# A change to a kernel

A Trainium2 kernel in raw Bass for eight cores. Each change is traced through the code before it is run; then its result is given, and at the end why.

## The inputs

From the reference program:

~~~python
kernel_name = 'mk_adj_preln_d4_adj_r2_31f38f'
~~~

The reference program's inputs, by name, type and shape, before any split over the cores:

~~~text
x: float32 [8, 1024, 64]
adj: float32 [1024, 1024]
L0_gnn_H: float32 [1024, 64]
L0_gnn_W: float32 [64, 64]
L0_gnn_W_ind: float32 [64, 64]
L0_gnn_a_node: float32 [64]
L0_gnn_a_gn: float32 [64]
L0_gnn_a_ge: float32 [64]
L0_gnn_fcW: float32 [64, 128]
L0_gnn_fcb: float32 [128]
L0_gnn_av: float32 [128]
L1_gnn_intervention_value: float32 [1, 64]
L1_gnn_W1: float32 [64, 128]
L1_gnn_b1: float32 [64]
L1_gnn_W2: float32 [64, 64]
L1_gnn_b2: float32 [64]
L2_gnn_Wh: float32 [8, 64, 128]
L2_gnn_bh: float32 [8, 128]
L2_gnn_W_out: float32 [1024, 64]
L2_gnn_b_out: float32 [64]
L3_gnn_W: float32 [64, 64]
~~~

## The kernel

This version passes the check below. Parts that the changes do not touch are left out, as marked.

~~~python
from contextlib import ExitStack
import numpy as np
import concourse.bass as bass
from concourse import mybir
B, N, F = 8, 1024, 64
E = 64
P = 128
T = N // P
TT = T // 2
HALF = N // 2
HEADS, HID = 8, 128
EPS = 1e-5
# ... lines 13 to 32 left out
X, XY = mybir.AxisListType.X, mybir.AxisListType.XY
W0_COLS = dict(proj=258, w_dup=F, node=F, gn=F, ge=F, h_t=N, h_nat=T * E, fc=2 * P, av=P, fcb=1)
W0_FIRST = 258 + 4 * F
W1_COLS = dict(w1a=P, w1b=P, w2=P, w2t=P, w3t=P, b1=1, b2=1, b2_row=F, iv=F, b_out=F,
               wh_t=HEADS * P, wh=HEADS * HID, w_out=HEADS * F, bh=HEADS)
class Steps:
    def __init__(self, eng, sem):
        self.eng, self.sem, self.n = eng, sem, 0
# ... lines 41 to 51 left out
def paired_tile(t):
    at = t % 2 * HALF + t // 2 * P
# ... lines 54 to 56 left out
def gnn_stack(nc, x, adj_t, adj_n, w0, w1, out):
    life = ExitStack()
    in_use = []
    def sb(name, shape, dt=fp32, scope=life):
        return scope.enter_context(nc.sbuf_tensor(name, shape, dt))
# ... lines 62 to 64 left out
    def sems(prefix, names):
        return {n: sem(f"{prefix}_{n}") for n in names.split()}
# ... lines 67 to 70 left out
    with life:
        ps = life.enter_context(nc.psum_tensor("ps", [P, 8, HALF], fp32))
        bank = [ps[:, i, :] for i in range(8)]
        xs = sb("xs", [P, T, F])
        hn = sb("hn", [P, T, F])
        hT = sb("hT", [P, HALF])
        ln_six, ln_two, ln_std = sb("ln_six", [P, T, 6]), sb("ln_two", [P, T, 2]), sb("ln_std", [P, T])
        ident = sb("ident", [P, P])
# ... lines 79 to 82 left out
        dinvT = sb("dinvT", [P, HALF])
# ... lines 84 to 87 left out
        adjT = sb("adjT", [P, T, N])
        r2 = sb("r2", [P, T, F])
        Gbd = sb("Gbd", [P, HEADS, P])
        nmax = sb("nmax", [P, GROUPS])
        zT = sb("zT", [P, HALF])
# ... lines 93 to 102 left out
        LN = "added stats var centred rooted inverse normal transposed ready"
        def ln_vector(eng, s, adds=None, between=None, to=xs, hn=hn):
# ... lines 105 to 107 left out
            for t in range(T):
                nc.vector.bn_stats(ln_six[:, t, :], to[:, t, :]).then_inc(s["stats"], 1)
            eng.wait_ge(s["stats"], T)
# ... lines 111 to 123 left out
                t = slice(a * TT, (a + 1) * TT)
                nc.vector.scalar_tensor_tensor(hn[:, t, :], hn[:, t, :], 0.0,
                                               ln_std[:, t].unsqueeze(2).to_broadcast([P, TT, F]), ALU.max, ALU.mult)\
                    .then_inc(s["normal"], 1)
        def ln_scalar(eng, s):
            eng.wait_ge(s["var"], T)
            nc.scalar.activation(ln_std[:, :], ln_two[:, :, 1], ACT.Sqrt, bias=eps_col[:, :])\
                .then_inc(s["rooted"], 1)
        def transpose_pair(dst, src, tt):
            return nc.tensor.transpose(dst[:, tt * P:(tt + 1) * P],
                                       src[:, 2 * tt:2 * tt + 2, :].rearrange("p a f -> p (a f)"), ident[:, :])
        def transpose_pairs(dst, src):
            for tt in range(TT):
                mm = transpose_pair(dst, src, tt)
            return mm
        def transpose_back(dst, src):
            for tt in range(TT):
                mm = nc.tensor.transpose(dst[:, tt * P:(tt + 1) * P], src[:, tt * P:(tt + 1) * P], ident[:, :])
            return mm
        def ln_tensor(eng, s, b, hn=hn):
            for tt in range(TT):
                if tt % 2 == 0:
                    eng.wait_ge(s["normal"], tt // 2 + 1)
                mm = transpose_pair(bank[b], hn, tt)
            mm.then_inc(s["transposed"], 1)
        def ln_transposed(eng, s, b, hT=hT):
            eng.wait_ge(s["transposed"], 1)
            nc.scalar.activation(hT[:, :], bank[b], ACT.Copy).then_inc(s["ready"], 1)
        def other_entries(eng, junk, q, done):
            if q % 4 >= 2:
# ... lines 154 to 159 stand in the diff
                                      start=q == 0, stop=q == T - 1)
            return mm
        l0 = ExitStack()
        w0_s = sb("w0_s", [P, sum(W0_COLS.values())], scope=l0)
        c = columns(w0_s, W0_COLS)
        h_nat = c["h_nat"].rearrange("p (t e) -> p t e", t=T)
        tri2 = sb("tri2", [E, 2, E], bf16, scope=l0)
        ones2 = sb("ones2", [E, P], bf16, scope=l0)
        w_prod = sb("w_prod", [P, 2, F], scope=l0)
        w_cols = sb("w_cols", [P, 2], scope=l0)
        s_rep = sb("s_rep", [P, 2, P], scope=l0)
        nav = sb("nav", [P, F], scope=l0)
        MT = sb("MT", [P, N], bf16, scope=l0)
        MX = sb("MX", [P, N], bf16, scope=l0)
        NT = sb("NT", [P, N], scope=l0)
        rank = sb("rank", [P, N], bf16, scope=l0)
        sel = sb("sel", [P, SLOTS, N], bf16, scope=l0)
        MN = sb("MN", [P, T, E], scope=l0)
        NN = sb("NN", [P, T, E], scope=l0)
        ne, none, cnt = (sb(n, [P, T], scope=l0) for n in ("ne", "none", "cnt"))
        valid = sb("valid", [P, T, SLOTS], scope=l0)
        cmax = sb("cmax", [P, 1], scope=l0)
        hW, hWi = sb("hW", [P, T, F], scope=l0), sb("hWi", [P, T, F], scope=l0)
        p_n = sb("p_n", [P, T], scope=l0)
        LG = sb("LG", [P, N], scope=l0)
        amax, namax, asum = (sb(n, [P, 1], scope=l0) for n in ("amax", "namax", "asum"))
        alT = sb("alT", [P, T, P], scope=l0)
        aggx = sb("aggx", [P, F + 2], scope=l0)
        geb, exg, he = (sb(n, [P, F], scope=l0) for n in ("geb", "exg", "he"))
        heT = sb("heT", [P, P], scope=l0)
# ... lines 190 to 201 left out
        acc = sb("acc", [P, T, F], scope=l0)
        rdeg, indT, gT, mixT, cT = (sb(n, [P, HALF], scope=l0) for n in ("rdeg", "indT", "gT", "mixT", "cT"))
        rows_s = sb("rows_s", [P, HALF], scope=l0)
        th = sb("th", [P, 2, 2, HALF], scope=l0)
# ... lines 206 to 210 left out
        k_ = sems("l0", "const zero own_v mask_t count mask_x ranks rank_out slots_chosen weights proj proj_v proj_s s "
                        "alpha_max alpha_exp alpha_inv alpha_t alpha_tv alpha_ts agg agg_out agg_exp he heT_p heT_v edge_z "
                        "tanh se aggx small small_v small_exp wgt gathered diff blended z elu_exp elu weighed acc "
                        "ind rows ind_out cmax_t rows_c rdeg ind_pre ind_tanh")
# ... lines 215 to 223 left out
        with nc.Block() as block:
            @block.sync
            def _(eng):
                eng.dma_start(xs[:, :, :], x).then_inc(x_in, 16)
                eng.dma_start(w0_s[:, 0:W0_FIRST], w0[:, 0:W0_FIRST]).then_inc(w0a_in, 16)
                eng.dma_start(w0_s[:, W0_FIRST:], w0[:, W0_FIRST:]).then_inc(w0_in, 16)
                for i in range(T // CHUNK):
                    s = slice(i * CHUNK, (i + 1) * CHUNK)
                    eng.dma_start(adjT[:, s, :], adj_t[:, s, :]).then_inc(adj_in[i], 16)
                eng.dma_start(w1_s[:, :], w1).then_inc(w1_in, 16)
                for s in (x_in, w0a_in, w0_in, w1_in, *adj_in):
                    eng.wait_ge(s, 16)
            @block.gpsimd
            def _(eng):
                nc.gpsimd.memset(ident[:, :], 0.0).then_inc(k_["zero"], 1)
                nc.gpsimd.memset(tri[:, :], 1.0).then_inc(k_["zero"], 1)
                nc.gpsimd.memset(tri2[:, :, :], 1.0).then_inc(k_["zero"], 1)
                nc.gpsimd.memset(ones2[:, :], 1.0).then_inc(k_["const"], 1)
                nc.gpsimd.memset(eps_col[:, :], EPS).then_inc(k_["const"], 1)
                nc.gpsimd.memset(one_col[:, :], 1.0).then_inc(k_["const"], 1)
                nc.gpsimd.memset(ones[:, :], 1.0).then_inc(k_["const"], 1)
                nc.gpsimd.memset(neg_one[:, :], -1.0).then_inc(k_["const"], 1)
                nc.gpsimd.memset(s_rep[:, :, :], 0.0).then_inc(k_["const"], 1)
                nc.gpsimd.memset(heT[:, :], 0.0).then_inc(k_["const"], 1)
                nc.gpsimd.memset(G2[:, :], 0.0).then_inc(k_["const"], 1)
                nc.gpsimd.memset(bad[:, :], 0.0).then_inc(k_["const"], 1)
                nc.gpsimd.memset(flags[:, :], 0).then_inc(k_["const"], 1)
                eng.wait_ge(k_["zero"], 3)
                eng.affine_select(out=ident[:, :], in_=ident[:, :], compare_op=ALU.not_equal, fill=1.0,
                                  base=0, pattern=[[-1, P]], channel_multiplier=1).then_inc(k_["const"], 1)
                eng.affine_select(out=tri[:, :], in_=tri[:, :], compare_op=ALU.is_ge, fill=0.0,
                                  base=0, pattern=[[1, P]], channel_multiplier=-1).then_inc(k_["const"], 1)
                eng.affine_select(out=tri2[:, :, :], in_=tri2[:, :, :], compare_op=ALU.is_ge, fill=0.0,
                                  base=0, pattern=[[0, 2], [1, E]], channel_multiplier=-1).then_inc(k_["const"], 1)
                for s in adj_in:
                    eng.wait_ge(s, 16)
                eng.dma_start(adj16[:, :, :], adj_n).then_inc(adj16_in, 16)
                eng.wait_ge(k_["wgt"], 2)
                for s in range(T + 2):
                    if s < T:
                        eng.wait_ge(k_["diff"], s + 1)
                        nc.gpsimd.tensor_tensor(dd[:, s % RING, :, :], dd[:, s % RING, :, :],
                                                beta[:, s, :].unsqueeze(2).to_broadcast([P, SLOTS, F]), ALU.mult)\
                            .then_inc(k_["blended"], 1)
                    if s >= 2:
                        i = s - 2
                        eng.wait_ge(k_["elu"], i + 1)
                        nc.gpsimd.tensor_tensor(ee[:, i % RING, :, :], ee[:, i % RING, :, :],
                                                wgt[:, i, :].unsqueeze(2).to_broadcast([P, SLOTS, F]), ALU.mult)\
                            .then_inc(k_["weighed"], 1)
                eng.wait_ge(adj16_in, 16)
            CONSTS = 13
            EARLY = T // 2
            @block.tensor
            def _(eng):
# ... lines 279 to 281 left out
                for h in range(2):
                    s = slice(h * HALF, (h + 1) * HALF)
# ... lines 284 to 294 left out
                eng.wait_ge(k_["mask_x"], 1)
                for h in range(2):
                    s = slice(h * HALF, (h + 1) * HALF)
                    mm = nc.tensor.matmul(bank[6 + h], tri2[:, :, :].rearrange("e a c -> e (a c)"), MX[0:E, s],
                                          start=True, stop=True)
                mm.then_inc(k_["ranks"], 1)
                eng.wait_ge(k_["proj_s"], 3)
                def degrees(t):
                    if t % CHUNK == 0:
                        eng.wait_ge(adj_in[t // CHUNK], 16)
                    for par in range(2):
                        mm = nc.tensor.matmul(bank[3][half(par), :], ones[:, 0:F],
                                              adjT[:, t, par * HALF:(par + 1) * HALF],
                                              start=t == 0, stop=t == T - 1)
                    return mm
                for t in range(EARLY):
                    degrees(t)
                eng.wait_ge(k_["rank_out"], 1)
                eng.wait_ge(k_["alpha_exp"], 1)
                for h in range(2):
                    for j in range(4):
                        mm = nc.tensor.transpose(bank[6 + h][:, j * P:(j + 1) * P],
                                                 LG[:, (4 * h + j) * P:(4 * h + j + 1) * P], ident[:, :])
                    mm.then_inc(k_["alpha_t"], 1)
                for t in range(EARLY, T):
                    mm = degrees(t)
                mm.then_inc(k_["rows"], 1)
                eng.wait_ge(k_["proj_v"], 3)
                eng.wait_ge(k_["alpha_tv"], 1)
                eng.wait_ge(k_["alpha_ts"], 1)
# ... lines 325 to 330 stand in the diff
                nc.tensor.matmul(bank[2][:, 0:P], c["fc"][:, 0:P], heT[:, :], start=True, stop=True)\
                    .then_inc(k_["edge_z"], 1)
                eng.wait_ge(k_["tanh"], 1)
                eng.wait_ge(k_["rows_c"], 1)
# ... lines 335 to 340 stand in the diff
                for j, t in enumerate(tile_order):
                    for k in range(SLOTS):
                        nc.tensor.matmul(sm[:, t, k, :], sel[:, k, j * P:(j + 1) * P], G1[:, F:F + 2],
                                         start=True, stop=False)
                        mm = nc.tensor.matmul(sm[:, t, k, :], sel[:, k, j * P:(j + 1) * P], G2[:, F:F + 2],
                                              start=False, stop=True)
                mm.then_inc(k_["small"], 1)
                for t in range(T):
                    j = tile_order.index(t)
                    if t >= 2:
                        eng.wait_ge(k_["z"], t - 1)
                    for k in range(SLOTS):
                        dst = bank[2 * (t % 2) + k // 5][:, k % 5 * F:(k % 5 + 1) * F]
                        nc.tensor.matmul(dst, sel[:, k, j * P:(j + 1) * P], G1[:, 0:F], start=True, stop=False)
                        mm = nc.tensor.matmul(dst, sel[:, k, j * P:(j + 1) * P], G2[:, 0:F], start=False, stop=True)
                    mm.then_inc(k_["gathered"], 1)
                    mm = adjacency_product(bank[6], hWi, t)
# ... lines 358 to 367 stand in the diff
                eng.wait_ge(k_["const"], CONSTS)
                ln_scalar(eng, ln0)
                nc.scalar.preload_act_table(ACT.Exp)
                ln_transposed(eng, ln0, 4)
                project_out(eng, nc.scalar.copy, 2, k_["proj_s"])
                eng.wait_ge(k_["alpha_max"], 1)
                nc.scalar.activation(LG[:, :], LG[:, :], ACT.Exp, bias=namax[:, :], accum_out=asum[:, :])\
                    .then_inc(k_["alpha_exp"], 1)
                eng.wait_ge(k_["alpha_t"], 2)
                nc.scalar.activation(alT[:, 4:8, :].rearrange("p t e -> p (t e)"), bank[7], ACT.Copy)\
                    .then_inc(k_["alpha_ts"], 1)
                eng.wait_ge(k_["rows"], 1)
                nc.scalar.activation(rows_s[:, :], bank[3], ACT.Copy).then_inc(k_["rows_c"], 1)
                eng.wait_ge(k_["agg_out"], 1)
                nc.scalar.activation(exg[:, :], aggx[:, 0:F], ACT.Exp).then_inc(k_["agg_exp"], 1)
                eng.wait_ge(k_["edge_z"], 1)
                nc.scalar.activation(th_e[:, :], bank[2][:, 0:P], ACT.Tanh, bias=c["fcb"]).then_inc(k_["tanh"], 1)
                eng.wait_ge(k_["small_v"], 1)
                nc.scalar.activation(ex2[:, :, :, :], ex2[:, :, :, :], ACT.Exp).then_inc(k_["small_exp"], 1)
                for t in range(T):
                    eng.wait_ge(k_["z"], t + 1)
                    if t >= RING:
                        eng.wait_ge(k_["acc"], t - RING + 1)
                    nc.scalar.activation(ee[:, t % RING, :, :], zz[:, t % RING, :, :], ACT.Exp, bias=neg_one[:, :])\
                        .then_inc(k_["elu_exp"], 1)
                for par in range(2):
                    eng.wait_ge(k_["ind_pre"], par + 1)
                    nc.scalar.activation(th[:, 0, par, :], bank[(4, 7)[par]], ACT.Tanh, bias=c["fcb"])\
                        .then_inc(k_["ind_tanh"], 1)
                eng.wait_ge(k_["ind_tanh"], 2)
            @block.vector
            def _(eng):
# ... lines 400 to 477 left out
                st.did(nc.vector.tensor_scalar(rdeg[:, :], rows_s[:, :], 1.0, None, ALU.max))
                st.wait()
                nc.vector.reciprocal(rdeg[:, :], rdeg[:, :]).then_inc(k_["rdeg"], 1)
# ... lines 481 to 524 left out
                for s in range(T + 3):
                    if s == T + 1:
                        eng.wait_ge(k_["ind"], 1)
                        eng.wait_ge(k_["rdeg"], 1)
                        nc.vector.tensor_tensor(indT[:, :], bank[6], rdeg[:, :], ALU.mult).then_inc(k_["ind_out"], 1)
# ... lines 530 to 549 left out
                    if s >= 3:
                        i = s - 3
                        eng.wait_ge(k_["weighed"], i + 1)
                        nc.vector.tensor_reduce(acc[:, i, :], ee[:, i % RING, :, :].rearrange("p k f -> p f k"), X,
                                                ALU.add).then_inc(k_["acc"], 1)
# ... lines 555 to 559 left out
                eng.wait_ge(k_["acc"], T)
# ... lines 561 to 563 left out
        with nc.Block() as block:
            def if_more(eng, body):
                need = eng.value_load(flags[0:1, 0:1])
                with eng.If(need > SLOTS):
                    body(eng)
            def more_tensor(eng):
# ... lines 570 to 584 left out
            def more_vector(eng):
# ... lines 586 to 591 left out
                for i in range(E - SLOTS):
# ... lines 593 to 595 left out
                    eng.wait_ge(m_["gathered"], i + 1)
                    st.did(nc.vector.scalar_tensor_tensor(split_col(ex2[:, 0, :, 0]), got[:, :, :, F], -1.0,
                                                          split_col(p_n[:, :]), ALU.mult, ALU.subtract))
                    st.did(nc.vector.tensor_tensor(split_col(ex2[:, 1, :, 0]), got[:, :, :, F + 1],
                                                   split_col(mx[:, :]), ALU.subtract))
                    st.wait()
                    nc.vector.scalar_tensor_tensor(ex2[:, 1, :, 0], ex2[:, 1, :, 0], 0.0, ne[:, :], ALU.min, ALU.mult)\
                        .then_inc(m_["small"], 1)
                    st.did(nc.vector.tensor_scalar(valid[:, :, 0], cnt[:, :], float(k + 1), None, ALU.is_ge))
                    st.did(nc.vector.tensor_tensor(split(d_all), split(hW[:, :, :]), got[:, :, :, 0:F], ALU.subtract))
                    st.wait()
                    eng.wait_ge(m_["exp_small"], i + 1)
                    st.did(nc.vector.tensor_scalar(beta[:, :, 0], ex2[:, 0, :, 0], 1.0, None, ALU.add))
                    st.did(nc.vector.tensor_tensor(wgt[:, :, 0], ex2[:, 1, :, 0], valid[:, :, 0], ALU.mult))
                    st.wait()
                    st.did(nc.vector.reciprocal(beta[:, :, 0], beta[:, :, 0]))
                    st.did(nc.vector.tensor_tensor(zacc[:, :], zacc[:, :], wgt[:, :, 0], ALU.add))
                    st.wait()
                    st.did(nc.vector.tensor_tensor(d_all, d_all, beta[:, :, 0].unsqueeze(2).to_broadcast([P, T, F]),
                                                   ALU.mult))
                    st.wait()
                    for b in range(2):
                        nc.vector.scalar_tensor_tensor(z_all[:, 4 * b:4 * b + 4, :], d_all[:, 4 * b:4 * b + 4, :], 1.0,
                                                       got[:, b, :, 0:F], ALU.add, ALU.add).then_inc(m_["z"], 1)
                    eng.wait_ge(m_["z"], 2 * i + 2)
                    eng.wait_ge(m_["exp_z"], i + 1)
                    st.did(nc.vector.scalar_tensor_tensor(e_all, e_all, 1.0, z_all, ALU.min, ALU.max))
                    st.wait()
                    st.did(nc.vector.tensor_tensor(e_all, e_all, wgt[:, :, 0].unsqueeze(2).to_broadcast([P, T, F]),
                                                   ALU.mult))
# ... lines 626 to 632 stand in the diff
        x_ = sems("mix", "root own g gT_p gT pre tanh odd_n dif dif_tanh mixed back added")
# ... lines 634 to 653 stand in the diff
                nc.scalar.activation(gT[:, :], bank[5], ACT.Copy).then_inc(x_["gT"], 1)
                for par in range(2):
                    eng.wait_ge(x_["pre"], par + 1)
                    nc.scalar.activation(th[:, 1, par, :], bank[2 + par], ACT.Tanh, bias=c["fcb"])\
                        .then_inc(x_["tanh"], 1)
                eng.wait_ge(x_["dif"], 1)
                nc.scalar.activation(cT[:, :], bank[4], ACT.Tanh, scale=0.5).then_inc(x_["dif_tanh"], 1)
                nc.scalar.preload_act_table(ACT.Sqrt)
                nc.scalar.activation(dinvT[:, :], rows_s[:, :], ACT.Sqrt, bias=one_col[:, :]).then_inc(x_["root"], 1)
                eng.wait_ge(x_["root"], 1)
            @block.vector
            def _(eng):
                st = Steps(eng, x_["own"])
                st.did(nc.vector.reciprocal(zacc[:, :], zacc[:, :]))
                st.wait()
                st.did(nc.vector.tensor_tensor(acc[:, :, :], acc[:, :, :], per_feature(zacc), ALU.mult))
                st.wait()
                nc.vector.tensor_scalar(acc[:, :, :], acc[:, :, :], -1.0, None, ALU.add).then_inc(x_["g"], 1)
                for q in range(T // 2):
                    other_entries(eng, odd0, q, x_["odd_n"])
                eng.wait_ge(x_["odd_n"], T // 2)
                eng.wait_ge(x_["gT"], 1)
                st.did(nc.vector.tensor_tensor(indT[:, :], indT[:, :], gT[:, :], ALU.subtract))
                eng.wait_ge(x_["dif_tanh"], 1)
                st.wait()
                st.did(nc.vector.scalar_tensor_tensor(indT[:, :], cT[:, :], -1.0, indT[:, :], ALU.add, ALU.mult))
                st.wait()
                nc.vector.scalar_tensor_tensor(mixT[:, :], indT[:, :], -0.5, gT[:, :], ALU.mult, ALU.add)\
                    .then_inc(x_["mixed"], 1)
                eng.wait_ge(x_["back"], 1)
                nc.vector.tensor_tensor(flat(xs), flat(xs), bank[6], ALU.add).then_inc(x_["added"], 1)
                eng.wait_ge(x_["added"], 1)
                st.wait()
# ... lines 687 to 689 left out
        OT = sb("OT", [P, HEADS, HALF], scope=l2)
# ... lines 691 to 697 left out
        hidT = sb("hidT", [P, HALF], scope=l1)
# ... lines 699 to 705 left out
        gsq = sb("gsq", [P, HALF], scope=l1)
# ... lines 707 to 709 left out
        with nc.Block() as block:
            @block.tensor
            def _(eng):
# ... lines 713 to 718 left out
                wt = w["wh_t"].rearrange("d (h a) -> d h a", h=HEADS)
# ... lines 720 to 730 left out
                for step in range(MAX_STEPS):
# ... lines 732 to 753 left out
                    for q in range(T):
                        for par in range(2):
                            mm = nc.tensor.matmul(bank[1][half(par), :], hn[:, q, :],
                                                  adjT[:, q, par * HALF:(par + 1) * HALF], start=False,
# ... lines 758 to 761 left out
            @block.scalar
            def _(eng):
                ln_scalar(eng, ln1)
                eng.wait_ge(v_["w12"], 1)
                nc.scalar.activation(w12[:, :], bank[5][:, 0:2 * P], ACT.Copy).then_inc(v_["w12_out"], 1)
                ln_transposed(eng, ln1, 4)
                eng.wait_ge(v_["g"], 1)
                nc.scalar.activation(gsq[:, :], bank[7], ACT.Square, accum_out=gsum[:, :]).then_inc(v_["g_sq"], 1)
                eng.wait_ge(v_["zero"], 1)
                for par in range(2):
                    nc.scalar.activation(Gbd[half(par), :, half(par)],
                                         bank[7][half(par), :].rearrange("f (h a) -> f h a", h=HEADS), ACT.Copy)\
                        .then_inc(v_["g_out"], 1)
                eng.wait_ge(v_["far"], 2)
                for step in range(MAX_STEPS):
                    for q in range(3 * step, min(3 * step + 3, T)):
                        for par in range(2):
                            rows = adjT[:, q, par * HALF:(par + 1) * HALF]
                            nc.scalar.activation(adjM[:, q, par * HALF:(par + 1) * HALF]
                                                 .rearrange("p (b t r) -> p b t r", t=TT, b=BLOCKS),
                                                 rows.rearrange("p (t b r) -> p b t r", t=TT, b=BLOCKS), ACT.Identity,
                                                 bias=far_col[:, :], scale=FAR).then_inc(v_["mask"], 1)
                    eng.wait_ge(v_["hid"], step + 1)
                    eng.wait_ge(v_["w12_out"], 3)
                    nc.scalar.activation(hidT[:, :], bank[1], ACT.Relu, bias=(b12 if step else w["b1"])[:, :])\
                        .then_inc(v_["hid_out"], 1)
                eng.wait_ge(v_["mask"], 2 * T)
                eng.wait_ge(v_["rep"], T)
                eng.wait_ge(v_["g_out"], 2)
            @block.gpsimd
            def _(eng):
                nc.gpsimd.memset(far_col[:, :], -FAR).then_inc(v_["far"], 1)
                nc.gpsimd.memset(ones16[:, :], 1.0).then_inc(v_["far"], 1)
                nc.gpsimd.memset(Gbd[:, :, :], 0.0).then_inc(v_["zero"], 1)
                for g in range(T):
                    nc.gpsimd.tensor_copy(rep[:, g, :, :], ident[:, g * ROWS:(g + 1) * ROWS].unsqueeze(1)
                                          .to_broadcast([P, HEADS, ROWS])).then_inc(v_["rep"], 1)
            @block.vector
            def _(eng):
# ... lines 801 to 807 left out
                def neighbours(q):
                    cols = adjT[:, q, :].rearrange("p (a t b r) -> p a b t r", a=2, t=TT, b=BLOCKS)
# ... lines 810 to 851 left out
        Xc, Vc = (adjT[:, 4 * i:4 * i + 4, :].rearrange("p q n -> p (q n)").rearrange("p (b c) -> p b c", b=BLOCKS)
# ... lines 853 to 862 left out
        with nc.Block() as block:
            @block.tensor
            def _(eng):
                def distances(blk):
                    par, o = divmod(blk, OCTS)
                    for q in range(T):
                        quad = q // TT
                        at = blk % 2 * 2 * COLS + quad * 2 * CAP
                        for j in range(4):
                            b0 = 8 * o + 2 * j
                            g0 = q * GROUPS + par * BLOCKS + b0
                            r0 = par * HALF + b0 * ROWS
# ... lines 875 to 908 left out
                def neighbours_turned(v):
# ... lines 910 to 912 left out
                    for i in range(WIDE):
                        mm = nc.tensor.transpose(bank[v][:, i * P:(i + 1) * P], Xc[:, v * WIDE + i, :], ident[:, :])
# ... lines 915 to 942 left out
                def weights_turned(s):
                    for par in range(2):
# ... lines 945 to 950 left out
                        for i in range(WIDE):
                            mm = nc.tensor.transpose(bank[4 + par][:, i * P:(i + 1) * P], Pb[:, s % 2, par, i, :],
                                                     ident[:, :])
# ... lines 954 to 986 left out
            @block.scalar
            def _(eng):
# ... lines 989 to 1044 left out
            @block.vector
            def _(eng):
# ... lines 1047 to 1119 left out
        cat, leaky = sb("cat", [P, 3, HALF], scope=l2), sb("leaky", [P, 4, HALF], scope=l2)
# ... lines 1121 to 1126 left out
        oT = sb("oT", [P, HALF], scope=l2)
        worst = sb("worst", [P, 2], scope=l2)
        badrow = sb("badrow", [1, 1], scope=l2)
        h_ = sems("out", "own cat biased leaky joined z z_out zf z_nat z_natv scores masked own_top top weights turned "
                         "turned_s turned_v values oT back r2 worst bad flags inverse scaled adj")
        ITEMS = 2 * HEADS
        L3 = "own dinv_p z z3 own_term base product scaled back sum stored"
        ln3, c_ = sems("ln3", LN), sems("l3", L3)
# ... lines 1135 to 1151 left out
        def last_vector(eng, ln, s, between=None):
            ln_vector(eng, ln, adds=r2[:, :, :], to=x3, hn=hn3)
# ... lines 1154 to 1181 left out
        block = program.enter_context(nc.Block())
        with ExitStack():
            @block.sync
            def _(eng):
                for i in range(T // CHUNK):
                    s = slice(i * CHUNK, (i + 1) * CHUNK)
                    eng.dma_start(adjT[:, s, :], adj_t[:, s, :]).then_inc(h_["adj"], 16)
                eng.wait_ge(h_["adj"], 16 * (T // CHUNK))
                need["sync"] = flag(eng)
                last_sync(eng, c_)
            @block.tensor
            def _(eng):
# ... lines 1194 to 1214 left out
                def scores(t):
# ... lines 1216 to 1219 left out
                    for h in range(2):
                        mm = nc.tensor.matmul(bank[2 * (t % 2) + h], zf[half(h), paired_tile(t)],
                                              zf[half(h), h * HALF:(h + 1) * HALF], start=True, stop=True)
                    mm.then_inc(h_["scores"], 1)
                def turned(t):
                    eng.wait_ge(h_["weights"], t + 1)
                    if t >= 1:
                        eng.wait_ge(h_["turned_s"], t)
                        eng.wait_ge(h_["turned_v"], t)
                    for j in range(T):
                        mm = nc.tensor.transpose(bank[4 + j // 4][:, j % 4 * P:(j % 4 + 1) * P],
                                                 Po[:, t % 2, j * P:(j + 1) * P], ident[:, :])
                    mm.then_inc(h_["turned"], 1)
                def values(i, js):
                    eng.wait_ge(h_["turned_s"], 4 * i + 4)
                    eng.wait_ge(h_["turned_v"], 4 * i + 4)
                    eng.wait_ge(h_["z_natv"], 1)
                    for j in js:
                        for par in range(2):
                            mm = nc.tensor.matmul(bank[7][half(par), 2 * i * P:2 * (i + 1) * P],
                                                  z_nat[:, tile_order[j], :],
                                                  PTo[:, par, j, 2 * i:2 * i + 2, :].rearrange("p t n -> p (t n)"),
                                                  start=j == 0, stop=j == T - 1)
                    return mm
                scores(0)
                scores(1)
                for t in range(T):
                    if t + 2 < T:
                        scores(t + 2)
                    if t >= 4:
                        at = 2 * (t - 4)
                        values(0, range(at, at + 2))
                    turned(t)
                values(1, range(T)).then_inc(h_["values"], 1)
# ... lines 1254 to 1262 stand in the diff
            def _(eng):
                for i in range(ITEMS):
                    h = i // 2
                    eng.wait_ge(h_["cat"], i + 1)
                    if i >= 3:
                        eng.wait_ge(h_["leaky"], i - 2)
                    nc.scalar.activation(cat[:, i % 3, :], bank[i % 4], ACT.Identity, bias=w["bh"][:, h:h + 1])\
                        .then_inc(h_["biased"], 1)
                eng.wait_ge(h_["z"], 1)
                nc.scalar.activation(zT[:, :], bank[7], ACT.Copy).then_inc(h_["z_out"], 1)
                for par in range(2):
                    nc.scalar.activation(zf[half(par), HALF:N], bank[7][half(1), :], ACT.Copy).then_inc(h_["zf"], 1)
                def weights(t):
                    eng.wait_ge(h_["top"], t + 1)
                    if t >= 2:
                        eng.wait_ge(h_["turned"], t - 1)
                    nc.scalar.activation(Po[:, t % 2, :], U[:, t % 2, :], ACT.Exp, bias=ntop[:, t:t + 1],
                                         accum_out=sum_o[:, t:t + 1]).then_inc(h_["weights"], 1)
                def turned(t):
                    eng.wait_ge(h_["turned"], t + 1)
                    nc.scalar.activation(PTo[:, t % 2, 0:4, t // 2, :], bank[4].rearrange("p (j n) -> p j n", j=4),
                                         ACT.Copy).then_inc(h_["turned_s"], 1)
                weights(0)
                for t in range(T):
                    if t + 1 < T:
                        weights(t + 1)
                    else:
                        nc.scalar.preload_act_table(ACT.Sqrt)
                    turned(t)
                eng.wait_ge(h_["values"], 1)
                nc.scalar.activation(oT[:, :], bank[7], ACT.Copy).then_inc(h_["oT"], 1)
                need["scalar"] = flag(eng)
                last_scalar(eng, ln3)
            @block.vector
            def _(eng):
# ... lines 1298 to 1306 left out
                for par in range(2):
                    nc.vector.tensor_copy(zf[half(par), 0:HALF], zT[half(0), :]).then_inc(h_["zf"], 1)
# ... lines 1309 to 1350 left out
                st.did(nc.vector.tensor_tensor(r2[:, :, :], bank[6].rearrange("p (t f) -> p t f", f=F),
                                               per_feature(sum_o), ALU.mult))
                st.wait()
                st.did(nc.vector.tensor_tensor(r2[:, :, :], r2[:, :, :],
                                               w["b_out"].unsqueeze(1).to_broadcast([P, T, F]), ALU.add))
                st.wait()
                nc.vector.scalar_tensor_tensor(r2[:, :, :], r2[:, :, :], 0.01, r2[:, :, :], ALU.mult, ALU.max)\
                    .then_inc(h_["r2"], 1)
                eng.wait_ge(h_["r2"], 1)
                def asked():
                    need["vector"] = flag(eng)
                last_vector(eng, ln3, c_, between=asked)
# ... lines 1363 to 1370 left out
        catg = sb("catg", [P, HALF], scope=gl)
# ... lines 1372 to 1374 left out
        g_ = sems("any", "own adj hT y y_out scores shifted weights normal turned turned_out sum sum_out cat biased "
                         "leaky z z_out back zg back2 r2")
        ln4, d_ = sems("ln4", LN), sems("l4", L3)
        with ExitStack():
# ... lines 1379 to 1381 left out
            def attend_tensor(eng, i, t, y, keys, rows):
                eng.wait_ge(g_["sum_out"], i)
                for h in range(2):
                    mm = nc.tensor.matmul(bank[h], y[0:F, paired_tile(t)], keys[0:F, h * HALF:(h + 1) * HALF],
# ... lines 1386 to 1388 left out
                for j in range(T):
                    mm = nc.tensor.transpose(bank[2 + j // 4][:, j % 4 * P:(j % 4 + 1) * P], Pg[:, j * P:(j + 1) * P],
                                             ident[:, :])
                mm.then_inc(g_["turned"], 1)
                eng.wait_ge(g_["turned_out"], i + 1)
                for j in range(T):
                    mm = nc.tensor.matmul(bank[4][0:F, 0:P], rows[:, tile_order[j], :], PTg[:, j, :],
# ... lines 1396 to 1422 left out
            def any_sync(eng):
                eng.wait_ge(h_["r2"], 1)
# ... lines 1425 to 1427 left out
            def any_tensor(eng):
                eng.wait_ge(c_["sum"], 1)
                eng.wait_ge(g_["hT"], 2)
                for h in range(HEADS):
                    for a in range(2):
                        n = 2 * h + a
                        eng.wait_ge(g_["y_out"], n)
                        nc.tensor.matmul(bank[5], Gbd[0:F, h, :], hTf[:, a * HALF:(a + 1) * HALF],
# ... lines 1436 to 1442 left out
                for i in range(2 * HEADS):
                    a, h = divmod(i, HEADS)
                    eng.wait_ge(g_["leaky"], i)
                    nc.tensor.matmul(bank[0], wh[0:F, h, :], OTg[:, h, a * HALF:(a + 1) * HALF],
# ... lines 1447 to 1452 left out
                for j in range(T):
                    mm = nc.tensor.transpose(bank[5][:, j * F:(j + 1) * F], yT[:, j * P:(j + 1) * P], ident[0:F, 0:F])
# ... lines 1455 to 1459 left out
                for j in range(T):
                    mm = nc.tensor.transpose(bank[5][:, j * F:(j + 1) * F], og[:, j * P:(j + 1) * P], ident[0:F, 0:F])
                mm.then_inc(g_["back2"], 1)
                eng.wait_ge(g_["r2"], 1)
                last_tensor(eng, ln4, d_)
            def any_scalar(eng):
                eng.wait_ge(c_["sum"], 1)
                nc.scalar.preload_act_table(ACT.Exp)
                for a in range(2):
                    nc.scalar.activation(hTf[:, a * HALF:(a + 1) * HALF], hT[half(a), :], ACT.Copy)\
                        .then_inc(g_["hT"], 1)
                for h in range(HEADS):
                    for a in range(2):
                        eng.wait_ge(g_["y"], 2 * h + a + 1)
                        nc.scalar.activation(yT[:, a * HALF:(a + 1) * HALF], bank[5][0:F, :], ACT.Copy)\
# ... lines 1475 to 1492 left out
            def any_vector(eng):
# ... lines 1494 to 1508 left out
                st.did(nc.vector.tensor_tensor(r2[:, :, :].rearrange("p (t a) f -> p t a f", a=2), in_tiles(bank[5]),
# ... lines 1510 to 1512 left out
                nc.vector.scalar_tensor_tensor(r2[:, :, :], r2[:, :, :], 0.01, r2[:, :, :], ALU.mult, ALU.max)\
                    .then_inc(g_["r2"], 1)
                eng.wait_ge(g_["r2"], 1)
# ... lines 1516 to 1518 left out
            block.sync(lambda eng: if_needed(eng, need["sync"], any_sync))
            block.tensor(lambda eng: if_needed(eng, need["tensor"], any_tensor))
            block.scalar(lambda eng: if_needed(eng, need["scalar"], any_scalar))
            block.vector(lambda eng: if_needed(eng, need["vector"], any_vector))
# ... lines 1523 to 1555 left out
def twice(a, axis=0):
# ... lines 1557 to 1562 left out
def kernel(x, adj, L0_gnn_H, L0_gnn_W, L0_gnn_W_ind, L0_gnn_a_node, L0_gnn_a_gn, L0_gnn_a_ge, L0_gnn_fcW, L0_gnn_fcb,
# ... lines 1564 to 1575 left out
        np.repeat(np.asarray(L0_gnn_av).reshape(P, 1), P, axis=1), np.asarray(L0_gnn_fcb).reshape(P, 1)], 1)
    W1, W2, Wh, Wo = (np.asarray(a) for a in (L1_gnn_W1, L1_gnn_W2, L2_gnn_Wh, L2_gnn_W_out))
    wh_t = twice(np.transpose(Wh, (2, 0, 1)), axis=2).reshape(P, HEADS * P)
    w1 = np.concatenate([
# ... lines 1580 to 1582 left out
        on_all(L2_gnn_b_out), wh_t, twice(np.transpose(Wh, (1, 0, 2)).reshape(F, HEADS * HID)),
# ... lines 1584 to 1591 left out
~~~

## The check

Each version is built for the chip and then run in the instruction-level simulator with its race detector on. The run must end, and the outputs must be finite and agree with the reference within bounds. A version can fail by a data race, a semaphore race, a deadlock, NaN or inf, wrong values, a read of memory that it has not written, or a refusal by the build. The simulator fills memory that was never written with NaN and refuses most reads of bytes that still belong to an earlier tile. The race detector takes semaphore waits and drains, with what follows from them, as order. Queue order serves between TensorE's matmuls and transposes, except in the row-tile case below; on another engine it does not order a compute instruction's write after an earlier compute instruction's read, whatever the distance. It also counts as data races, when nothing orders them, two engines on one PSUM bank and 32-partition quadrant, reads included; two matmuls from different row tiles of one tiling mode into one bank and quadrant; and two Pool instructions in which different Q7 cores both read or both write the same 16 partitions, the cores being counted from each operand's start partition. A wait on an engine's compute instruction covers its earlier compute instructions. Most reads of SBUF or PSUM bytes last written under another tensor's name are refused, padding included.

## Change 1, to the kernel above

~~~diff
--- before.py
+++ after.py
@@ -154,6 +154,9 @@
                 eng.wait_ge(done, q % 4 - 1)
             nc.vector.scalar_tensor_tensor(junk[:, q % 2, :], adjT[:, q, :], 0.0, adjT[:, q, :], ALU.not_equal,
                                            ALU.not_equal, accum_out=odd_n[:, q:q + 1]).then_inc(done, 1)
+        def keep_clock(b, n, rows):
+            for _ in range(n):
+                nc.tensor.matmul(bank[b][:, HALF // 2:HALF], ident[:, :], rows, start=True, stop=True)
         def adjacency_product(dst, src, q):
             for par in range(2):
                 mm = nc.tensor.matmul(dst[half(par), :], src[:, q, :], adjT[:, q, par * HALF:(par + 1) * HALF],
@@ -325,6 +328,8 @@
                 for j, t in enumerate(tile_order):
                     mm = nc.tensor.matmul(bank[0][:, 0:F], alT[:, j, :], hW[:, t, :], start=j == 0, stop=j == T - 1)
                 mm.then_inc(k_["agg"], 1)
+                idle = adjT[:, 0, 0:HALF // 2]
+                keep_clock(5, 2, idle)
                 eng.wait_ge(k_["he"], 1)
                 nc.tensor.transpose(bank[1][0:F, 0:P], he[:, :], ident[:, :]).then_inc(k_["heT_p"], 1)
                 eng.wait_ge(k_["heT_v"], 1)
@@ -335,6 +340,9 @@
                 nc.tensor.matmul(bank[3][:, 0:E], c["av"], th_e[:, 0:E], start=True, stop=True)
                 nc.tensor.matmul(bank[3][:, E:E + 1], th_e[:, :], c["av"][:, 0:1], start=True, stop=True)\
                     .then_inc(k_["se"], 1)
+                keep_clock(5, 2, idle)
+                eng.wait_ge(k_["rdeg"], 1)
+                keep_clock(5, 2, idle)
                 eng.wait_ge(k_["slots_chosen"], SLOTS)
                 eng.wait_ge(k_["aggx"], 3)
                 sm = bank[4][:, 0:T * SLOTS * 2].rearrange("p (t k a) -> p t k a", t=T, k=SLOTS)
@@ -358,10 +366,17 @@
                 mm.then_inc(k_["ind"], 1)
                 nc.tensor.transpose(bank[5][0:1, 0:P], cmax[:, :], ident[:, :]).then_inc(k_["cmax_t"], 1)
                 eng.wait_ge(k_["small_v"], 1)
+                for i in range(T - 2, T + 1):
+                    eng.wait_ge(k_["z"], min(i + 1, T))
+                    keep_clock(5, 2, idle)
+                    eng.wait_ge(k_["acc"], i - 1)
+                    keep_clock(5, 2, idle)
                 eng.wait_ge(k_["ind_out"], 1)
                 for par in range(2):
                     nc.tensor.matmul(bank[(4, 7)[par]], c["fc"][:, par * P:(par + 1) * P], indT[:, :],
                                      start=True, stop=True).then_inc(k_["ind_pre"], 1)
+                eng.wait_ge(k_["acc"], T - 1)
+                keep_clock(5, 4, idle)
             @block.scalar
             def _(eng):
                 nc.scalar.preload_act_table(ACT.Sqrt)
@@ -626,7 +641,10 @@
                     st.wait()
                     st.did(nc.vector.tensor_tensor(acc[:, :, :], acc[:, :, :], e_all, ALU.add))
                     st.wait()
-            block.tensor(lambda eng: if_more(eng, more_tensor))
+            @block.tensor
+            def _(eng):
+                keep_clock(4, 6, adjT[:, 0, 0:HALF // 2])
+                if_more(eng, more_tensor)
             block.scalar(lambda eng: if_more(eng, more_scalar))
             block.vector(lambda eng: if_more(eng, more_vector))
         odd0 = ee[:, :, :, :].rearrange("p i k f -> p (i k f)")[:, 0:N].bitcast(bf16).rearrange("p (a n) -> p a n", a=2)
@@ -634,20 +652,26 @@
         with nc.Block() as block:
             @block.tensor
             def _(eng):
+                idle = adjT[:, 0, 0:HALF // 2]
+                keep_clock(0, 4, idle)
                 eng.wait_ge(x_["g"], 1)
                 transpose_pairs(bank[5], acc).then_inc(x_["gT_p"], 1)
+                keep_clock(0, 1, idle)
                 eng.wait_ge(x_["gT"], 1)
                 for par in range(2):
                     nc.tensor.matmul(bank[2 + par], c["fc"][:, par * P:(par + 1) * P], gT[:, :],
                                      start=True, stop=True).then_inc(x_["pre"], 1)
+                keep_clock(0, 3, idle)
                 eng.wait_ge(x_["tanh"], 2)
                 for kind, av in enumerate((nav[:, :], c["av"][:, 0:F])):
                     for par in range(2):
                         mm = nc.tensor.matmul(bank[4][half(par), :], av, th[:, kind, par, :],
                                               start=kind == 0, stop=kind == 1)
                 mm.then_inc(x_["dif"], 1)
+                keep_clock(0, 5, idle)
                 eng.wait_ge(x_["mixed"], 1)
                 transpose_back(bank[6], mixT).then_inc(x_["back"], 1)
+                keep_clock(0, 4, idle)
             @block.scalar
             def _(eng):
                 eng.wait_ge(x_["gT_p"], 1)
@@ -1254,9 +1278,15 @@
                 eng.wait_ge(h_["worst"], 1)
                 nc.tensor.matmul(bank[0][0:1, 0:4], ones[:, 0:1], bad[:, :], start=True, stop=True)\
                     .then_inc(h_["bad"], 1)
+                idle = w["wh_t"][:, 0:HALF // 2]
                 eng.wait_ge(h_["oT"], 1)
                 transpose_back(bank[6], oT).then_inc(h_["back"], 1)
                 need["tensor"] = flag(eng)
+                keep_clock(5, 4, idle)
+                eng.wait_ge(h_["r2"], 1)
+                keep_clock(5, 4, idle)
+                eng.wait_ge(ln3["stats"], T)
+                keep_clock(5, 3, idle)
                 eng.wait_ge(h_["adj"], 16 * (T // CHUNK))
                 last_tensor(eng, ln3, c_)
             @block.scalar
~~~

### Trace

Step 1, the hunks in order.
- Helper: `keep_clock(b, n, rows)` issues n fp32 matmuls of `ident` against 256 columns, into `bank[b][:, 256:512]`, on all 128 partitions, with no semaphore.
- After `agg`: two into bank 5, reading `adjT[:, 0, 0:256]`.
- After `se`: two, a new wait `rdeg` >= 1, two more, all bank 5.
- After the `cmax_t` transpose: three trips of waits on `z` and `acc` with four matmuls each, then a wait `acc` >= 7 and four more, bank 5.
- Second block: six into bank 4 ahead of the `if_more` branch.
- Mix block: 4, 1, 3, 5 and 4 into bank 0.
- Output block: 4, 4 and 3 into bank 5 from `w["wh_t"]`, with waits on `r2` and `ln3["stats"]`.

Step 2, operands. `ident` is [128,128] fp32 and the rows are [128,256] fp32, so the output is [128,256], 1024 bytes, inside one 2 KiB bank. The contraction is 128 partitions, so no separate row tile is involved. The shapes are legal. `ident` is covered by `CONSTS`, which guards the constants elsewhere; TensorE has already used it in the `LG` transposes. `adjT[:, 0]` landed before `degrees(0)`, through `eng.wait_ge(adj_in[t // CHUNK], 16)`. Both operands are written before the first new read.

Step 3, data lost through start=True? The Trainium skill's PSUM page says that `first_mm` clears the bits of the whole bank in the written quadrants and leaves the data. In bank 5 the only later group printed in the first block is a one-shot transpose, and in banks 0 and 4 no printed group is open across a `keep_clock`. The group in bank 0 (`agg`) has ended and the write goes to bank 5. No partial sum is lost.

Step 4, first bank 5 calls. TensorE has waited for `proj_s` 3, `proj_v` 3, `alpha_tv` and `alpha_ts`. Earlier readers of bank 5 on VectorE would be in lines 400 to 477, which are left out; nothing printed shows one still open.

Step 5, can `rdeg` >= 1 deadlock? VectorE computes it from `rows_s`, after `rows_c`, which ScalarE increments after `rows`, which TensorE issued earlier. The reciprocal stands before the `s` loop. Only a VectorE wait on `small` ahead of line 480 would close a cycle, and no printed line shows that.

Step 6, the pacing waits. T = 8, so i = 6, 7, 8. The waits are z >= 7, acc >= 5; z >= 8, acc >= 6; z >= 8, acc >= 7. All eight `gathered` increments and `ind` are already issued, so VectorE, Pool and ScalarE can go on without TensorE. `ind_out` comes at s = 9, and `acc` = 7 comes at the same s, with i = 6. Nothing before them waits on `ind_pre`. No deadlock here.

Step 7, who else touches bank 5 at that time? The line before is `nc.tensor.transpose(bank[5][0:1, 0:P], cmax[:, :], ident[:, :]).then_inc(k_["cmax_t"], 1)`. Its product must be read out of PSUM, since `flags[0:1, 0:1]` is loaded in the next block to decide `need > SLOTS`. ScalarE's program in this block is printed from the first hunk line on and never waits on `cmax_t`; Pool cannot touch PSUM. The reader is therefore VectorE, in left-out lines.

Step 8, where can that read stand? `cmax_t` is issued after `gathered` for t = 7, which waits for `z` >= 6. A read ahead of the loop would deadlock the passing code, so it is in lines 530 to 549, 555 to 559 or 561 to 563. The last two ranges are after the loop, that is after `acc` = 8, and suit a flag needed only by the next block.

Step 9, is that read ordered against the new writes? TensorE signals `cmax_t` before the new matmuls, so VectorE's wait on it does not cover them. For the opposite order TensorE has to wait on something that VectorE increments after the read. Its waits are `small_v`, `z` 7 and 8, `acc` 5, 6 and 7, and `ind_out`. The last of these, `acc` = 7, comes at s = 9; `acc` = 8 at s = 10 is not waited for. A read after the loop is behind all of them, so even `keep_clock(5, 4, idle)` at the end is unordered with it. To escape, the read would have to stand before the increment of `z` to 7, inside a pipeline where it would stall VectorE on the final gather.

Step 10, do different columns help? The read takes columns 0 to 127 of partition 0, the writes columns 256 to 511 of partitions 0 to 127. Quadrant 0 of bank 5 is shared. The Trainium skill's PSUM page states that two engines in one bank and quadrant collide even on disjoint columns. The distance between the columns closes nothing.

Step 11, second block. Bank 4 was last read by ScalarE for `ind_tanh`, and ScalarE waits `ind_tanh` >= 2 before its block ends. In the mix block ScalarE reads bank 4 after `dif`, an increment on a later TensorE matmul. Closed.

Step 12, mix block. ScalarE reads banks 5, 2, 3 and 4, VectorE reads bank 6; none reads bank 0. The last four matmuls are unawaited, but the following uses of bank 0 by other engines would have to follow a TensorE write, whose wait covers the earlier ones.

Step 13, output block. Bank 5 was read as `turned_v`, and `values(1, ...)` waited for 4 * 1 + 4 = 8 of them. `wh_t` is part of the still used `w`. `ln3["stats"]` needs `r2`, which needs `back`, already issued; VectorE's `asked` flag depends on `bad`, also issued. The bank used by `last_tensor` is left out. No printed fault.

Step 14, weighing. The deadlock and shape questions close. What stays open is the `cmax` read from bank 5 by VectorE against the TensorE matmuls issued after `cmax_t` with no wait on that read. The exact line is left out, yet the printed lines leave it almost only late places. The forecast is a PSUM bank conflict in the first block, reported as a data race; a pass would need the read to stand before `z` = 7.

Verdict before the run: it fails with a data race (chance of passing: 32 in 100).

### Result

The version failed with a data race.

~~~text
PsumBankConflict: PSUM bank conflict (core 0): DVE READ(ps) and the earlier PE WRITE(ps) both use PSUM bank 5, partitions 0-31, and nothing orders them: the earlier instruction is PE instruction #411 and engine DVE is only synchronized with PE instructions through #393.
Prior Instruction I-573 :  PE Matmult out=[dt.float32@ps_set+2816:[[4096, 128], [1, 256]]] in=[dt.float32@adjT_set:[[8192, 128], [1, 256]], dt.float32@ident_set:[[128, 128], [1, 128]]] start_tensor_calc=True stop_tensor_calc=True tile_size=(128, 128) tile_position=(0, 0) 
Current Instruction I-858 : DVE TensorReduce out=[dt.float32@more_set:[[1, 1], [1, 1]]] in=[dt.float32@ps_set+2560:[[4096, 1], [1, 128]]] op=AluOpType.max axis=AxisListType.X  update:S[l0_own_v]++1
~~~

## Trying a fix

Step 9 found it: DVE's TensorReduce I-858 reads `cmax` at ps+2560, bank 5, while the filler PE #411 writes ps+2816, the same bank; DVE is ordered only through #393. Bank 0 suits the late fillers: `z` >= 7 releases tile 6's banks before the first.

~~~diff
--- before.py
+++ after.py
@@ -369,7 +369,7 @@
                 for i in range(T - 2, T + 1):
                     eng.wait_ge(k_["z"], min(i + 1, T))
-                    keep_clock(5, 2, idle)
+                    keep_clock(0, 2, idle)
                     eng.wait_ge(k_["acc"], i - 1)
-                    keep_clock(5, 2, idle)
+                    keep_clock(0, 2, idle)
                 eng.wait_ge(k_["ind_out"], 1)
                 for par in range(2):
@@ -377,5 +377,5 @@
                                      start=True, stop=True).then_inc(k_["ind_pre"], 1)
                 eng.wait_ge(k_["acc"], T - 1)
-                keep_clock(5, 4, idle)
+                keep_clock(0, 4, idle)
             @block.scalar
             def _(eng):
~~~

After `cmax_t` no filler touches bank 5, so DVE's wait on that transpose covers every earlier write there. Tile 7 uses banks 2 and 3, and `z` >= 7 is the same release that a further even tile would need for bank 0. Counts and waits stay the same. The risk is a left-out late read of bank 0, or a hidden conflict in the later blocks, whose fillers have not yet been reached. Chance of passing: 84 in 100.

The patched version passed the check.

The run confirms the cure: the late fillers keep their count and waits, and no order is added or overlap given up. The passing run also settles, for the checker, a late read of bank 0, which the forecast left to left-out lines. "After `cmax_t` no filler touches bank 5" does not hold for the output block, which still calls `keep_clock(5, 4, idle)`. The patched version was not run on a chip.

## Why change 1 failed

The deciding rule is on the Trainium skill's PSUM page: two engines must not be in one bank and quadrant unordered, even on disjoint columns. Before the change, TensorE's only writes after `cmax_t` in this block went to banks 4 and 7, so the late read had bank 5 to itself. By that page an overlap in time raises `PSUM_COLLISION` and mostly corrupts the read, here a value that goes to `more`.

The trace in hindsight. The forecast was right, and by the right cause. Steps 7 to 10 decided it, and they hold. Steps 7 to 9 placed the read by inference, because its line is left out; the message confirms the engine, the bank, the 128 columns and the missing order.

Step 5 is too narrow where it says that only a wait on `small` would close a cycle: a VectorE wait ahead of line 480 on any signal that TensorE raises after the new `rdeg` wait, `gathered` for one, would do so too. Steps 4, 5, 12 and 13 also leaned on left-out lines. The patched version keeps the calls and waits that they weigh and passes, which settles for the checker the doubts about the early bank 5 calls, the `rdeg` wait, bank 0 in the mix block and the output block.

To carry over. When filler matmuls are added after a transpose that another engine still has to read, check that the read is ordered against every filler in the same PSUM bank and quadrant, whatever the columns: either TensorE waits for the read first, or, where the filler leaves the columns to be read alone, the read waits for the filler. A semaphore raised by the transpose does not cover matmuls issued after it.
